# A change to a kernel

A Trainium2 kernel in raw Bass. Each change is traced through the code before it is run; then its result is given, and at the end why.

## The kernel

This version passes the check below. Parts that the changes do not touch are left out, as marked.

~~~python
from contextlib import ExitStack
import concourse.bass as bass
from concourse import mybir
F32 = mybir.dt.float32
I32 = mybir.dt.int32
ALU = mybir.AluOpType
ACT = mybir.ActivationFunctionType
AX_X = mybir.AxisListType.X
P = 128
UNROLL = 5
# ... lines 11 to 35 stand in the diff
    x_rows = x.rearrange("(p j) d -> p j d", j=J)
    out_rows = out.rearrange("(p j) d -> p j d", j=J)
    table_rows = table.rearrange("(p j) d -> p j d", j=J)
    with ExitStack() as ctx:
        def sb(name, shape, dt=F32):
            return ctx.enter_context(nc.sbuf_tensor(name, shape, dt))
        def ps(name, shape):
            return ctx.enter_context(nc.psum_tensor(name, shape, F32))
# ... lines 44 to 50 stand in the diff
        w_upd2_sb = sb("w_upd2_sb", [D, D])
        b_msg1_bc = sb("b_msg1_bc", [P, D])
        b_upd2_bc = sb("b_upd2_bc", [P, D])
        b_msg2_col = sb("b_msg2_col", [D, 1])
        b_upd1_col = sb("b_upd1_col", [D, 1])
        b_msg2_rep = sb("b_msg2_rep", [D, P])
        w_both = sb("w_both", [D, D])
# ... lines 58 to 99 stand in the diff
        dst_loaded = sem("dst_loaded")
        cols_loaded = sem("cols_loaded")
        x_loaded = [sem(f"x_loaded{k}") for k in range(UNROLL)]
        consts_made = sem("consts_made")
        iota_made = sem("iota_made")
        iota_moved = sem("iota_moved")
        prod_ready = sem("prod_ready")
        b_rep_made = sem("b_rep_made")
        both_made = sem("both_made")
        dve_step = sem("dve_step")
        bounds_made = sem("bounds_made")
        ranges_stored = sem("ranges_stored")
        base_loaded = sem("base_loaded")
# ... lines 113 to 119 left out
        h_made = sem("h_made")
        h_turned = sem("h_turned")
        h_t_made = sem("h_t_made")
        table_ready = sem("table_ready")
        update_ready = sem("update_ready")
        table_made = sem("table_made")
        update_made = sem("update_made")
        table_stored = [sem(f"table_stored{k}") for k in range(UNROLL)]
        pool_turns = sem("pool_turns")
        act_turns = sem("act_turns")
        index_loaded = [sem(f"index_loaded{k}") for k in range(UNROLL)]
        attr_loaded = [sem(f"attr_loaded{k}") for k in range(UNROLL)]
        gathered = [sem(f"gathered{k}") for k in range(UNROLL)]
        pre_ready = sem("pre_ready")
        summed = sem("summed")
        relued = sem("relued")
        masks_made = sem("masks_made")
        seg_ready = sem("seg_ready")
        accumulated = sem("accumulated")
        rel_made = sem("rel_made")
        wide_masks = sem("wide_masks")
        wide_ready = sem("wide_ready")
# ... lines 142 to 147 stand in the diff
        u_added = sem("u_added")
        u_relued = sem("u_relued")
# ... lines 150 to 156 stand in the diff
        block = ctx.enter_context(nc.Block())
        @block.sync
        def _(sp):
# ... lines 160 to 165 stand in the diff
            with sp.Fori(1, GBODIES) as i:
# ... lines 167 to 187 stand in the diff
            for k in range(UNROLL):
                load_res(0, k)
            with sp.Fori(1, GBODIES) as i:
                for k in range(UNROLL):
                    sp.wait_ge(out_stored[k], i * 16)
                    load_res(i, k)
        @block.gpsimd
        def _(pool):
            pool.memset(identity[:, :], 1.0).then_inc(pool_turns, 1)
            pool.wait_ge(pool_turns, 1)
# ... lines 198 to 211 stand in the diff
                for k in range(UNROLL):
                    pool.wait_ge(index_loaded[k], i * 16 + 16)
                    pool.sem_inc(pool_turns, 1)
                    for t in range(TILES):
                        pool.indirect_dma_start(rows[:, k, t, :], None, table,
                                                bass.IndirectOffsetOnAxis(index[:, k, t:t + 1], 0))\
                            .then_inc(gathered[k], 16)
            with pool.Fori(0, GBODIES) as i:
                for k in range(UNROLL):
                    pool.wait_ge(res_loaded[k], i * 16 + 16)
                    pool.tensor_tensor(x_res[:, k], x_res[:, k],
                                       b_upd2_bc[0:NP, :].unsqueeze(1).to_broadcast([NP, ROWS, D]), ALU.add)\
                        .then_inc(res_biased, 1)
        @block.tensor
        def _(pe):
# ... lines 227 to 245 stand in the diff
                for k in range(UNROLL):
                    if not last or k + 1 < UNROLL:
                        turn_h(i * UNROLL + (k + 1), (k + 1) % UNROLL)
                    node_products(i * UNROLL + k, k)
            turn_h(0, 0)
            with pe.Fori(0, GBODIES - 1) as i:
# ... lines 252 to 311 stand in the diff
                last.then_inc(o_ready, 1)
            def out_groups(i, last):
                for k in range(UNROLL):
                    if not last or k + 2 < UNROLL:
                        update_products(i * UNROLL + (k + 2), (k + 2) % UNROLL)
                    out_products(i * UNROLL + k, k)
            pe.wait_ge(edges_done, 1)
            update_products(0, 0)
            update_products(1, 1)
            with pe.Fori(0, GBODIES - 1) as i:
                out_groups(i, False)
            out_groups(GBODIES - 1, True)
        @block.scalar
        def _(act):
            for tile, source in W_LOADS:
                act.dma_start(tile, source).then_inc(w_loaded, 16)
            for credited in (h_made, u_relued, update_made, update_ready, h_turned, seg_ready, o_ready):
                act.sem_inc(credited, CREDIT)
            act.wait_ge(w_loaded, 16 * len(W_LOADS))
            act.wait_ge(consts_made, 2)
            def deviation(i):
                act.wait_ge(stats_made, i + 1)
                act.sem_inc(act_turns, 1)
                j = i * BLOCK
# ... lines 336 to 342 stand in the diff
                    last = act.activation(h[:, k, r, :], x_all[:, bass.ds(j, 1), :].rearrange("p a d -> p (a d)"),
# ... lines 344 to 350 stand in the diff
                               bias=b_upd1_col[:, :]).then_inc(update_made, 1)
            def node_groups(i, last):
                for k in range(UNROLL):
                    if not last or k + 2 < UNROLL:
                        if k + 2 == UNROLL:
                            act.wait_ge(scales_made, i + 2)
                            act.sem_inc(act_turns, 1)
                        normalise(i * UNROLL + (k + 2), (k + 2) % UNROLL)
                    if not last and k == 1:
                        deviation(i + 1)
                    update_out(i * UNROLL + k, k)
            deviation(0)
            act.wait_ge(scales_made, 1)
            normalise(0, 0)
            normalise(1, 1)
# ... lines 366 to 380 stand in the diff
                    if not last or k + 1 < UNROLL:
                        relu_u(i * UNROLL + (k + 1), (k + 1) % UNROLL)
                    store(i * UNROLL + k, k)
            relu_u(0, 0)
            with act.Fori(0, GBODIES - 1) as i:
                out_groups(i, False)
            out_groups(GBODIES - 1, True)
            for k in range(UNROLL):
                act.wait_ge(out_stored[k], 16 * GBODIES)
        @block.vector
# ... lines 391 to 396 stand in the diff
            dve.tensor_reduce(bounds[:, 1, :], dst_chunks, AX_X, ALU.max).then_inc(dve_step, 1)
            dve.wait_ge(bounds_made, 1)
            dve.wait_ge(dve_step, 1)
            dve.tensor_tensor(bounds[:, 2, :], bounds[:, 1, :], bounds[:, 0, :], ALU.subtract).then_inc(bounds_made, 1)
            def statistics(i, k):
                dve.wait_ge(x_loaded[k], i * 16 + 16)
                for r in range(ROWS):
                    j = (i * UNROLL + k) * ROWS + r
                    last = dve.bn_stats(stats[:, k * ROWS + r, :],
                                        x_all[:, bass.ds(j, 1), :].rearrange("p a d -> p (a d)"))
                last.then_inc(stats_taken, 1)
            def join_statistics(i):
                dve.wait_ge(stats_taken, i * UNROLL + UNROLL)
                _, mean_e, squares_e, _, mean_o, squares_o = (stats[:, :, q] for q in range(6))
                dve.tensor_tensor(mean_sum[:, :], mean_e, mean_o, ALU.add).then_inc(halves_joined, 1)
                dve.tensor_tensor(mean_gap[:, :], mean_e, mean_o, ALU.subtract).then_inc(halves_joined, 1)
                dve.tensor_tensor(squares[:, :], squares_e, squares_o, ALU.add).then_inc(halves_joined, 1)
                dve.wait_ge(halves_joined, i * 4 + 3)
                dve.tensor_tensor(mean_gap[:, :], mean_gap[:, :], mean_gap[:, :], ALU.mult).then_inc(halves_joined, 1)
                dve.wait_ge(halves_joined, i * 4 + 4)
                dve.scalar_tensor_tensor(squares[:, :], mean_gap[:, :], D / 4.0, squares[:, :], ALU.mult, ALU.add)\
                    .then_inc(stats_made, 1)
            def scales(i):
                dve.wait_ge(deviation_made, i + 1)
                block = rstd[:, bass.ds(i * BLOCK, BLOCK)]
                dve.reciprocal(block, block).then_inc(rstd_made, 1)
                dve.wait_ge(rstd_made, i + 1)
# ... lines 424 to 431 stand in the diff
                    dve.wait_ge(table_stored[k], i * 16)
                dve.wait_ge(table_ready, i * UNROLL + (k + 1))
                dve.tensor_tensor(table_out[:, k], seg[0:NP, k % 2, :].rearrange("p (r d) -> p r d", r=ROWS),
                                  b_msg1_bc[0:NP, :].unsqueeze(1).to_broadcast([NP, ROWS, D]), ALU.add)\
                    .then_inc(table_made, 1)
            def node_groups(i, first, last):
                between = {0: (0, 1, 2), 1: (3, 4)}
                for k in range(UNROLL):
                    if not last or k + 1 < UNROLL:
                        h_t_out(i * UNROLL + (k + 1), (k + 1) % UNROLL)
                    if not last:
                        for s in between.get(k, ()):
# ... lines 444 to 446 left out
                        if k == 2:
                            scales(i + 1)
                    table_rows_out(i, k, first)
            for k in range(UNROLL):
                statistics(0, k)
            join_statistics(0)
            scales(0)
            dve.wait_ge(w_loaded, 16 * len(W_LOADS))
            h_t_out(0, 0)
            node_groups(0, True, False)
            with dve.Fori(1, GBODIES - 1) as i:
                node_groups(i, False, False)
# ... lines 459 to 545 stand in the diff
            def out_groups(i, last):
                for k in range(UNROLL):
                    if not last or k + 1 < UNROLL:
                        add_update(i * UNROLL + (k + 1), (k + 1) % UNROLL)
                    add_residual(i * UNROLL + k, k)
            add_update(0, 0)
            with dve.Fori(0, GBODIES - 1) as i:
                out_groups(i, False)
            out_groups(GBODIES - 1, True)
def kernel(x, src, dst, edge_attr_64, L0_gnn_msg_w1, L0_gnn_msg_b1, L0_gnn_msg_w2, L0_gnn_msg_b2, L0_gnn_upd_w1,
           L0_gnn_upd_b1, L0_gnn_upd_w2, L0_gnn_upd_b2):
    import numpy as np
    import concourse.bacc as bacc
    from concourse.bass_utils import run_bass_kernel_spmd
    x, src, dst, attr = (np.asarray(a) for a in (x, src, dst, edge_attr_64))
# ... lines 561 to 563 left out
    e, k_attr = attr.shape
    chunks = e // CHUNK
    arrays = {
        "x": x,
        "src": src.reshape(chunks, TILES, P).transpose(0, 2, 1),
        "dst_rows": dst.reshape(chunks // UNROLL, UNROLL, CHUNK),
        "dst_cols": dst.reshape(chunks, TILES, P).transpose(2, 0, 1),
        "attr": attr.reshape(chunks, CHUNK, k_attr).transpose(0, 2, 1),
        "w_src": w1[:d], "w_attr": w1[d:], "b_msg1": b1.reshape(1, d), "w_msg2_t": w2.T, "b_msg2": b2.reshape(d, 1),
# ... lines 573 to 581 left out
~~~

## The check

Each version is built for the chip and then run in the instruction-level simulator with its race detector on. The run must end, and the outputs must be finite and agree with the reference within bounds. A version can fail by a data race, a semaphore race, a deadlock, NaN or inf, wrong values, a read of memory that it has not written, or a refusal by the build. The simulator fills memory that was never written with NaN and refuses most reads of bytes that still belong to an earlier tile.

## Change 1, to the kernel above

~~~diff
--- before.py
+++ after.py
@@ -11,25 +11,29 @@
 TILES = 5
 CHUNK = TILES * P
 WINDOW = 128
-WIDE = 512
+WIDE = 256
+EARLY = 15
 ROWS = 4
 EPS = 1e-5
-BACK = [1, 3, 2, 2, 2]
-CREDIT = 5
+BACK = [1, 2, 2, 2, 2]
+BACK_SIX = [2, 2, 2, 2, 2, 2]
+CREDIT = 6
+def after(step, back=0):
+    return step + (CREDIT + 1 - back)
 def gnn_layer(nc, x, src, dst_rows, dst_cols, attr, w_src, w_attr, b_msg1, w_msg2_t, b_msg2, w_node, w_agg, b_upd1,
               w_upd2, b_upd2, out):
     N, D = x.shape
     CHUNKS, K_ATTR, _ = attr.shape
-    BODIES = CHUNKS // UNROLL
+    BODIES = (CHUNKS - EARLY) // UNROLL
     NP = N // (ROWS * UNROLL * 5)
     J = N // NP
     GROUPS = J // ROWS
     GBODIES = GROUPS // UNROLL
     BLOCK = UNROLL * ROWS
     WINDOWS = -(-N // WIDE)
-    PADDED = WINDOWS * WIDE
+    PADDED = max(WINDOWS + 1, J * D // WIDE) * WIDE
     CP = dst_rows.shape[0]
-    assert D == P and CHUNKS % UNROLL == 0 and GROUPS % UNROLL == 0 and NP <= P and NP * J == N
+    assert D == P and CHUNKS % UNROLL == 0 and EARLY % UNROLL == 0 and EARLY < BODIES and GROUPS % UNROLL == 0 and NP <= P and NP * J == N
     assert N - 1 + WINDOW <= PADDED and J * D <= PADDED and CP * UNROLL == CHUNKS
     table = nc.dram_tensor("table", (N, D), F32, kind="Internal").ap()
     ranges = nc.dram_tensor("ranges", (2, CHUNKS), F32, kind="Internal").ap()
@@ -44,7 +48,7 @@
         def sem(name):
             return ctx.enter_context(nc.semaphore(name))
         w_src_sb = sb("w_src_sb", [D, D])
-        w_attr_sb = sb("w_attr_sb", [K_ATTR, D])
+        w_attr_sb = sb("w_attr_sb", [2 * K_ATTR, D])
         w_msg2_t_sb = sb("w_msg2_t_sb", [D, D])
         w_node_sb = sb("w_node_sb", [D, D])
         w_agg_sb = sb("w_agg_sb", [D, D])
@@ -58,42 +62,55 @@
         bias_both = sb("bias_both", [P, D])
         identity = sb("identity", [P, P])
         eps = sb("eps", [P, 1])
-        iota_sb = sb("iota_sb", [P, WIDE])
         sums = sb("sums", [P, PADDED])
         update = sb("update", [P, PADDED])
         x_all = sums[0:NP, 0:J * D].rearrange("p (j d) -> p j d", d=D)
-        dst_sb = sb("dst_sb", [P, CHUNKS, TILES], I32)
         dst_rel = sb("dst_rel", [P, CHUNKS, TILES])
+        dst_sb = dst_rel[:, :, :].bitcast(I32)
         bounds = sb("bounds", [CP, 3, UNROLL])
         base_bc = sb("base_bc", [P, CHUNKS])
-        span_row = sb("span_row", [1, CHUNKS])
-        base_row = sb("base_row", [1, CHUNKS], I32)
         span_max = sb("span_max", [1, 1])
         span_int = sb("span_int", [1, 1], I32)
         rel = sb("rel", [P, TILES])
         index = sb("index", [P, UNROLL, TILES], I32)
         rows = sb("rows", [P, UNROLL, TILES, D])
-        attrs = sb("attrs", [K_ATTR, UNROLL, CHUNK])
+        attr_space = sb("attr_space", [2 * K_ATTR, UNROLL * CHUNK])
+        attrs = attr_space[0:K_ATTR, :].rearrange("f (k e) -> f k e", k=UNROLL)
+        attrs_early = attr_space[K_ATTR:2 * K_ATTR, 0:CHUNK]
+        span_row = attr_space[K_ATTR:K_ATTR + 1, CHUNK:CHUNK + CHUNKS]
+        base_row = attr_space[K_ATTR:K_ATTR + 1, CHUNK + CHUNKS:CHUNK + 2 * CHUNKS].bitcast(I32)
         hidden = sb("hidden", [P, UNROLL, TILES * D])
-        masks = sb("masks", [P, TILES * WIDE])
-        mask = masks[:, 0:2 * TILES * WINDOW].rearrange("p (k t w) -> p k t w", k=2, t=TILES)
-        mask_wide = masks[:, :].rearrange("p (t w) -> p t w", t=TILES)
+        space = sb("space", [P, UNROLL * ROWS * D])
+        mask = space[:, 0:2 * TILES * WINDOW].rearrange("p (k t w) -> p k t w", k=2, t=TILES)
+        mask_wide = space[:, 0:TILES * WIDE].rearrange("p (t w) -> p t w", t=TILES)
+        h_early_t = space[:, 2 * CHUNK:3 * CHUNK]
+        h_early = space[:, 3 * CHUNK:4 * CHUNK].rearrange("p (t d) -> p t d", t=TILES)
         dst_chunks = hidden[0:CP].rearrange("p k f -> p (k f)").bitcast(I32).rearrange("p (k f) -> p k f", k=UNROLL)
+        index_early = sb("index_early", [P, EARLY, TILES], I32)
+        early = sb("early", [P, EARLY, TILES, D])
+        stats_early = sb("stats_early", [P, TILES, 6])
+        sum_early = sb("sum_early", [P, TILES])
+        gap_early = sb("gap_early", [P, TILES])
+        squares_early = sb("squares_early", [P, TILES])
+        rstd_early = sb("rstd_early", [P, TILES])
+        shift_early = sb("shift_early", [P, TILES])
         stats = sb("stats", [NP, BLOCK, 6])
         mean_sum = sb("mean_sum", [NP, BLOCK])
         mean_gap = sb("mean_gap", [NP, BLOCK])
         squares = sb("squares", [NP, BLOCK])
-        rstd = sb("rstd", [NP, J])
-        shift = sb("shift", [NP, J])
-        table_out = sb("table_out", [NP, UNROLL, ROWS, D])
+        rstd = attr_space[0:NP, CHUNK + 2 * CHUNKS:CHUNK + 2 * CHUNKS + J]
+        shift = attr_space[0:NP, CHUNK + 2 * CHUNKS + J:CHUNK + 2 * CHUNKS + 2 * J]
+        table_out = space[0:NP, :].rearrange("p (k r d) -> p k r d", k=UNROLL, r=ROWS)
+        iota_sb = space[:, 0:WIDE]
         x_res = table_out
         h = rows[0:NP, :, 0:ROWS, :]
         h_t = hidden[:, :, 0:ROWS * NP]
         u = h_t
         pre = ps("pre", [P, 2, 1024])
         seg = ps("seg", [P, 2, 512])
-        iota_ps = ps("iota_ps", [P, WIDE])
-        setup_ps = ps("setup_ps", [P, 2, P])
+        iota_ps = ps("iota_ps", [P, 512])
+        spare = ps("spare", [P, 512])
+        iota = iota_ps[:, 0:WIDE]
         bank = [pre[:, 0, 0:512], pre[:, 0, 512:1024], pre[:, 1, 0:512], pre[:, 1, 512:1024], iota_ps[:, :]]
         bank = [b[:, 0:ROWS * NP] for b in bank]
         w_loaded = sem("w_loaded")
@@ -142,6 +159,18 @@
         wide_added = sem("wide_added")
         sums_cleared = sem("sums_cleared")
         edges_done = sem("edges_done")
+        index_early_loaded = sem("index_early_loaded")
+        gathered_early = sem("gathered_early")
+        attr_early_loaded = sem("attr_early_loaded")
+        early_stats = sem("early_stats")
+        early_joined = sem("early_joined")
+        early_squares = sem("early_squares")
+        early_deviation = sem("early_deviation")
+        early_rstd = sem("early_rstd")
+        early_scales = sem("early_scales")
+        early_normal = sem("early_normal")
+        early_turned = sem("early_turned")
+        early_moved = sem("early_moved")
         res_loaded = [sem(f"res_loaded{k}") for k in range(UNROLL)]
         res_biased = sem("res_biased")
         u_ready = sem("u_ready")
@@ -150,7 +179,7 @@
         o_ready = sem("o_ready")
         o_made = sem("o_made")
         out_stored = [sem(f"out_stored{k}") for k in range(UNROLL)]
-        W_LOADS = [(w_src_sb[:, :], w_src), (w_attr_sb[:, :], w_attr), (w_msg2_t_sb[:, :], w_msg2_t),
+        W_LOADS = [(w_src_sb[:, :], w_src), (w_attr_sb[0:K_ATTR, :], w_attr), (w_attr_sb[K_ATTR:, :], w_attr), (w_msg2_t_sb[:, :], w_msg2_t),
                    (w_node_sb[:, :], w_node), (w_agg_sb[:, :], w_agg), (w_upd2_sb[:, :], w_upd2),
                    (b_msg1_bc[:, :], b_msg1.to_broadcast([P, D])), (b_upd2_bc[:, :], b_upd2.to_broadcast([P, D])),
                    (b_msg2_col[:, :], b_msg2), (b_upd1_col[:, :], b_upd1)]
@@ -160,6 +189,7 @@
             def load_x(i, k):
                 j = (i * UNROLL + k) * ROWS
                 sp.dma_start(x_all[:, bass.ds(j, ROWS), :], x_rows[:, bass.ds(j, ROWS), :]).then_inc(x_loaded[k], 16)
+            sp.dma_start(index_early[:, :, :], src[0:EARLY].rearrange("c p t -> p c t")).then_inc(index_early_loaded, 16)
             sp.dma_start(dst_chunks, dst_rows).then_inc(dst_loaded, 16)
             for k in range(UNROLL):
                 load_x(0, k)
@@ -167,21 +197,32 @@
                 for k in range(UNROLL):
                     sp.wait_ge(x_loaded[k], i * 16)
                     load_x(i, k)
-            sp.dma_start(dst_sb[:, :, :], dst_cols).then_inc(cols_loaded, 16)
+            sp.dma_start(dst_sb, dst_cols).then_inc(cols_loaded, 16)
             sp.wait_ge(bounds_made, 2)
             sp.dma_start(ranges[0].rearrange("(p k) -> p k", k=UNROLL), bounds[:, 0, :]).then_inc(ranges_stored, 16)
             sp.dma_start(ranges[1].rearrange("(p k) -> p k", k=UNROLL), bounds[:, 2, :]).then_inc(ranges_stored, 16)
             sp.wait_ge(ranges_stored, 32)
             sp.dma_start(base_bc[:, :], ranges[0:1, :].to_broadcast([P, CHUNKS])).then_inc(base_loaded, 16)
-            sp.dma_start(span_row[:, :], ranges[1:2, :]).then_inc(base_loaded, 16)
-            with sp.Fori(0, BODIES) as i:
-                for k in range(UNROLL):
-                    c = i * UNROLL + k
-                    sp.wait_ge(summed, c + 1)
+            sp.dma_start(span_row, ranges[1:2, :]).then_inc(base_loaded, 16)
+            with sp.Fori(0, GBODIES) as i:
+                for k in range(UNROLL):
+                    g = i * UNROLL + k
+                    sp.wait_ge(table_made, after(g))
+                    sp.dma_start(table_rows[:, bass.ds(g * ROWS, ROWS), :], table_out[:, k]).then_inc(table_stored[k], 16)
+            def load_chunks(i, n, steps):
+                for k in range(UNROLL):
+                    c = i * UNROLL + (k + EARLY)
+                    sp.wait_ge(summed, after(n + k, steps))
                     sp.dma_start(index[:, k, :], src[bass.ds(c, 1)].rearrange("a p t -> p (a t)"))\
                         .then_inc(index_loaded[k], 16)
                     sp.dma_start(attrs[:, k, :], attr[bass.ds(c, 1)].rearrange("a f e -> f (a e)"))\
                         .then_inc(attr_loaded[k], 16)
+            with sp.Fori(0, EARLY) as i:
+                load_chunks(i, i * (UNROLL + 1), UNROLL + 1)
+                sp.wait_ge(summed, after(i * (UNROLL + 1), 1))
+                sp.dma_start(attrs_early, attr[bass.ds(i, 1)].rearrange("a f e -> f (a e)")).then_inc(attr_early_loaded, 16)
+            with sp.Fori(EARLY, BODIES) as i:
+                load_chunks(i, i * UNROLL + EARLY, UNROLL)
             def load_res(i, k):
                 j = (i * UNROLL + k) * ROWS
                 sp.dma_start(x_res[:, k], x_rows[:, bass.ds(j, ROWS), :]).then_inc(res_loaded[k], 16)
@@ -198,14 +239,13 @@
             pool.affine_select(out=identity[:, :], in_=identity[:, :], compare_op=ALU.is_equal, fill=0.0, base=0,
                                pattern=[[-1, P]], channel_multiplier=1).then_inc(consts_made, 1)
             pool.memset(eps[:, :], EPS).then_inc(consts_made, 1)
-            pool.iota(iota_sb[:, :], pattern=[[1, WIDE]], base=0, channel_multiplier=0,
+            pool.iota(iota_sb, pattern=[[1, WIDE]], base=0, channel_multiplier=0,
                       allow_small_or_imprecise_dtypes=True).then_inc(iota_made, 1)
-            with pool.Fori(0, GBODIES) as i:
-                for k in range(UNROLL):
-                    g = i * UNROLL + k
-                    pool.wait_ge(table_made, g + CREDIT + 1)
-                    pool.sem_inc(pool_turns, 1)
-                    pool.dma_start(table_rows[:, bass.ds(g * ROWS, ROWS), :], table_out[:, k]).then_inc(table_stored[k], 16)
+            pool.wait_ge(index_early_loaded, 16)
+            for c in range(EARLY):
+                for t in range(TILES):
+                    pool.indirect_dma_start(early[:, c, t, :], None, x, bass.IndirectOffsetOnAxis(index_early[:, c, t:t + 1], 0))\
+                        .then_inc(gathered_early, 16)
             for k in range(UNROLL):
                 pool.wait_ge(table_stored[k], 16 * GBODIES)
             with pool.Fori(0, BODIES) as i:
@@ -227,19 +267,19 @@
             pe.wait_ge(w_loaded, 16 * len(W_LOADS))
             pe.wait_ge(consts_made, 2)
             def turn_h(g, k):
-                pe.wait_ge(h_made, g + CREDIT + 1)
-                pe.wait_ge(h_t_made, g + CREDIT + 1 - BACK[k])
+                pe.wait_ge(h_made, after(g))
+                pe.wait_ge(h_t_made, after(g, BACK[k]))
                 for r in range(ROWS):
                     last = pe.transpose(pre[:, k % 2, r * NP:(r + 1) * NP], h[:, k, r, :], identity[0:NP, 0:NP])
                 last.then_inc(h_turned, 1)
             def node_products(g, k):
-                pe.wait_ge(h_t_made, g + CREDIT + 1)
-                pe.wait_ge(table_made, g + CREDIT + 1 - BACK[k])
+                pe.wait_ge(h_t_made, after(g))
+                pe.wait_ge(table_made, after(g, BACK[k]))
                 for r in range(ROWS):
                     last = pe.matmul(seg[0:NP, k % 2, r * D:(r + 1) * D], h_t[:, k, r * NP:(r + 1) * NP],
                                      w_src_sb[:, :], start=True, stop=True)
                 last.then_inc(table_ready, 1)
-                pe.wait_ge(update_made, g + CREDIT + 1 - BACK[k])
+                pe.wait_ge(update_made, after(g, BACK[k]))
                 pe.matmul(pre[:, k % 2, 512:512 + ROWS * NP], w_node_sb[:, :], h_t[:, k, :],
                           start=True, stop=True).then_inc(update_ready, 1)
             def node_groups(i, last):
@@ -252,60 +292,94 @@
                 node_groups(i, False)
             node_groups(GBODIES - 1, True)
             pe.wait_ge(b_rep_made, 1)
-            pe.matmul(setup_ps[:, 0, :], w_msg2_t_sb[:, :], w_agg_sb[:, :], start=True, stop=True)
-            pe.matmul(setup_ps[:, 1, :], b_msg2_rep[:, :], w_agg_sb[:, :], start=True, stop=True).then_inc(prod_ready, 1)
-            def attr_products(i, k):
+            pe.matmul(spare[:, 0:D], w_msg2_t_sb[:, :], w_agg_sb[:, :], start=True, stop=True)
+            pe.matmul(spare[:, D:2 * D], b_msg2_rep[:, :], w_agg_sb[:, :], start=True, stop=True).then_inc(prod_ready, 1)
+            def attr_products(i, n, k, back):
                 pe.wait_ge(attr_loaded[k], i * 16 + 16)
-                pe.wait_ge(summed, i * UNROLL + (k + CREDIT + 1 - BACK[k]))
+                pe.wait_ge(summed, after(n + k, back[k]))
                 for t in range(TILES):
-                    last = pe.matmul(pre[:, k % 2, t * D:(t + 1) * D], attrs[:, k, t * P:(t + 1) * P], w_attr_sb[:, :],
-                                     start=True, stop=True)
+                    last = pe.matmul(pre[:, k % 2, t * D:(t + 1) * D], attrs[:, k, t * P:(t + 1) * P],
+                                     w_attr_sb[0:K_ATTR, :], start=True, stop=True)
                 last.then_inc(pre_ready, 1)
-            def segment_sums(i, k):
-                pe.wait_ge(masks_made, i * UNROLL + (k + 1))
-                pe.wait_ge(accumulated, i * UNROLL + (k + CREDIT + 1 - BACK[k]))
+            def early_products(i, n):
+                pe.wait_ge(attr_early_loaded, i * 16 + 16)
+                pe.wait_ge(early_moved, i * 2 + 2)
+                pe.wait_ge(summed, after(n + UNROLL, 2))
+                for t in range(TILES):
+                    pe.matmul(pre[:, UNROLL % 2, t * D:(t + 1) * D], attrs_early[:, t * P:(t + 1) * P],
+                              w_attr_sb[K_ATTR:, :], start=True, stop=False)
+                    last = pe.matmul(pre[:, UNROLL % 2, t * D:(t + 1) * D], h_early_t[:, t * P:(t + 1) * P],
+                                     w_src_sb[:, :], start=False, stop=True)
+                last.then_inc(pre_ready, 1)
+            def turn_early(i, k):
+                if k == 2:
+                    pe.wait_ge(early_normal, i + 1)
+                    for t in range(TILES - 1):
+                        last = pe.transpose(spare[:, t * P:(t + 1) * P], h_early[:, t, :], identity[:, :])
+                    last.then_inc(early_turned, 1)
+                if k == 3:
+                    pe.wait_ge(early_moved, i * 2 + 1)
+                    pe.transpose(spare[:, 0:P], h_early[:, TILES - 1, :], identity[:, :]).then_inc(early_turned, 1)
+            def hidden_slot(k):
+                return k if k < UNROLL else 2
+            def segment_sums(n, k, back):
+                pe.wait_ge(masks_made, n + (k + 1))
+                pe.wait_ge(accumulated, after(n + k, back[k]))
                 for t in range(TILES):
                     pe.matmul(seg[:, k % 2, WINDOW:2 * WINDOW], bias_both[:, :], mask[:, k % 2, t, :],
                               start=(t == 0), stop=(t == TILES - 1))
-                pe.wait_ge(relued, i * UNROLL + (k + 1))
+                pe.wait_ge(relued, n + (k + 1))
                 for t in range(TILES):
-                    last = pe.matmul(seg[:, k % 2, 0:WINDOW], hidden[:, k, t * D:(t + 1) * D], mask[:, k % 2, t, :],
-                                     start=(t == 0), stop=(t == TILES - 1))
+                    last = pe.matmul(seg[:, k % 2, 0:WINDOW], hidden[:, hidden_slot(k), t * D:(t + 1) * D],
+                                     mask[:, k % 2, t, :], start=(t == 0), stop=(t == TILES - 1))
                 last.then_inc(seg_ready, 1)
-            def wide_sums(i, k, w):
-                pe.wait_ge(relued, i * UNROLL + (k + 1))
-                pe.wait_ge(wide_masks, (i * UNROLL + k) * WINDOWS + w + 1)
-                for t in range(TILES):
-                    pe.matmul(seg[:, 0, :], hidden[:, k, t * D:(t + 1) * D], mask_wide[:, t, :], start=(t == 0), stop=(t == TILES - 1))
-                for t in range(TILES):
-                    last = pe.matmul(seg[:, 1, :], bias_both[:, :], mask_wide[:, t, :],
-                                     start=(t == 0), stop=(t == TILES - 1))
-                last.then_inc(wide_ready, 1)
+            def wide_sums(n, k):
+                with pe.Fori(0, WINDOWS) as w:
+                    pe.wait_ge(relued, n + (k + 1))
+                    pe.wait_ge(wide_masks, (n + k) * WINDOWS + w + 1)
+                    for t in range(TILES):
+                        pe.matmul(seg[:, 0, 0:WIDE], hidden[:, hidden_slot(k), t * D:(t + 1) * D], mask_wide[:, t, :],
+                                  start=(t == 0), stop=(t == TILES - 1))
+                    for t in range(TILES):
+                        last = pe.matmul(seg[:, 1, 0:WIDE], bias_both[:, :], mask_wide[:, t, :],
+                                         start=(t == 0), stop=(t == TILES - 1))
+                    last.then_inc(wide_ready, 1)
+            def edge_steps(i, n, steps, wide):
+                back = BACK if steps == UNROLL else BACK_SIX
+                for k in range(steps):
+                    if k < UNROLL:
+                        attr_products(i, n, k, back)
+                    else:
+                        early_products(i, n)
+                    if wide:
+                        wide_sums(n, k)
+                    elif k > 0:
+                        segment_sums(n, k - 1, back)
+                    if steps > UNROLL:
+                        turn_early(i, k)
+                if not wide:
+                    segment_sums(n, steps - 1, back)
+            def edge_loops(wide):
+                with pe.Fori(0, EARLY) as i:
+                    edge_steps(i, i * (UNROLL + 1), UNROLL + 1, wide)
+                with pe.Fori(EARLY, BODIES) as i:
+                    edge_steps(i, i * UNROLL + EARLY, UNROLL, wide)
             pe.wait_ge(both_made, 2)
-            pe.wait_ge(update_made, GROUPS + CREDIT)
+            pe.wait_ge(update_made, after(GROUPS - 1))
             pe.wait_ge(span_known, 1)
             span = pe.value_load(span_int[0:1, 0:1], min_val=0, max_val=N)
             with pe.If(span < WINDOW):
-                with pe.Fori(0, BODIES) as i:
-                    for k in range(UNROLL):
-                        attr_products(i, k)
-                        if k > 0:
-                            segment_sums(i, k - 1)
-                    segment_sums(i, UNROLL - 1)
+                edge_loops(wide=False)
             with pe.Else():
-                with pe.Fori(0, BODIES) as i:
-                    for k in range(UNROLL):
-                        attr_products(i, k)
-                        with pe.Fori(0, WINDOWS) as w:
-                            wide_sums(i, k, w)
+                edge_loops(wide=True)
             def update_products(g, k):
-                pe.wait_ge(u_added, g + 1)
+                pe.wait_ge(u_added, after(g, UNROLL))
                 pe.matmul(bank[k], w_both[:, :],
                           sums[:, 0:N].rearrange("f (p j) -> f j p", j=J)[:, bass.ds(g * ROWS, ROWS), :],
                           start=True, stop=True).then_inc(u_ready, 1)
             def out_products(g, k):
-                pe.wait_ge(u_relued, g + CREDIT + 1)
-                pe.wait_ge(o_made, g + CREDIT + 1 - BACK[k])
+                pe.wait_ge(u_relued, after(g))
+                pe.wait_ge(o_made, after(g, BACK[k]))
                 for r in range(ROWS):
                     last = pe.matmul(seg[0:NP, k % 2, r * D:(r + 1) * D], u[:, k, r * NP:(r + 1) * NP], w_upd2_sb[:, :],
                                      start=True, stop=True)
@@ -336,7 +410,7 @@
                 act.activation(rstd[:, bass.ds(j, BLOCK)], squares[:, :], ACT.Sqrt,
                                scale=1.0 / D, bias=eps[0:NP, :]).then_inc(deviation_made, 1)
             def normalise(g, k):
-                act.wait_ge(h_turned, g + 1)
+                act.wait_ge(h_turned, after(g, UNROLL))
                 act.sem_inc(act_turns, 1)
                 for r in range(ROWS):
                     j = g * ROWS + r
@@ -344,7 +418,7 @@
                                           ACT.Relu, scale=rstd[:, bass.ds(j, 1)], bias=shift[:, bass.ds(j, 1)])
                 last.then_inc(h_made, 1)
             def update_out(g, k):
-                act.wait_ge(update_ready, g + CREDIT + 1)
+                act.wait_ge(update_ready, after(g))
                 act.sem_inc(act_turns, 1)
                 act.activation(update[:, 0:N].rearrange("f (p j) -> f j p", j=J)[:, bass.ds(g * ROWS, ROWS), :],
                                pre[:, k % 2, 512:512 + ROWS * NP].rearrange("f (r p) -> f r p", r=ROWS), ACT.Identity,
@@ -366,15 +440,34 @@
             with act.Fori(0, GBODIES - 1) as i:
                 node_groups(i, False)
             node_groups(GBODIES - 1, True)
-            with act.Fori(0, BODIES) as i:
-                for k in range(UNROLL):
-                    act.wait_ge(summed, i * UNROLL + (k + CREDIT + 1))
-                    act.activation(hidden[:, k, :], hidden[:, k, :], ACT.Relu).then_inc(relued, 1)
+            def relu_hidden(n, k):
+                slot = k if k < UNROLL else 2
+                act.wait_ge(summed, after(n + k))
+                act.activation(hidden[:, slot, :], hidden[:, slot, :], ACT.Relu).then_inc(relued, 1)
+            def early_h(i, k):
+                if k == 0:
+                    act.wait_ge(early_squares, i + 1)
+                    act.activation(rstd_early[:, :], squares_early[:, :], ACT.Sqrt, scale=1.0 / D, bias=eps[:, :])\
+                        .then_inc(early_deviation, 1)
+                if k == 1:
+                    act.wait_ge(early_scales, i + 1)
+                    act.sem_inc(act_turns, 1)
+                    for t in range(TILES):
+                        last = act.activation(h_early[:, t, :], early[:, bass.ds(i, 1), t, :].rearrange("p a d -> p (a d)"),
+                                              ACT.Relu, scale=rstd_early[:, t:t + 1], bias=shift_early[:, t:t + 1])
+                    last.then_inc(early_normal, 1)
+            with act.Fori(0, EARLY) as i:
+                for k in range(UNROLL + 1):
+                    relu_hidden(i * (UNROLL + 1), k)
+                    early_h(i, k)
+            with act.Fori(EARLY, BODIES) as i:
+                for k in range(UNROLL):
+                    relu_hidden(i * UNROLL + EARLY, k)
             def store(g, k):
-                act.wait_ge(o_made, g + CREDIT + 1)
+                act.wait_ge(o_made, after(g))
                 act.dma_start(out_rows[:, bass.ds(g * ROWS, ROWS), :], x_res[:, k]).then_inc(out_stored[k], 16)
             def relu_u(g, k):
-                act.wait_ge(u_added, g + CREDIT + 1)
+                act.wait_ge(u_added, after(g))
                 act.activation(u[:, k], u[:, k], ACT.Relu).then_inc(u_relued, 1)
             def out_groups(i, last):
                 for k in range(UNROLL):
@@ -391,6 +484,8 @@
         def _(dve):
             for credited in (summed, accumulated, h_t_made, table_made, u_added, o_made):
                 dve.sem_inc(credited, CREDIT)
+            dve.wait_ge(iota_made, 1)
+            dve.tensor_copy(iota, iota_sb).then_inc(iota_moved, 1)
             dve.memset(update[:, N:PADDED], 0.0)
             dve.wait_ge(dst_loaded, 16)
             dve.tensor_reduce(bounds[:, 0, :], dst_chunks, AX_X, ALU.min).then_inc(bounds_made, 1)
@@ -424,8 +519,8 @@
                 dve.scalar_tensor_tensor(shift[:, bass.ds(i * BLOCK, BLOCK)], mean_sum[:, :], -0.5, block,
                                          ALU.mult, ALU.mult).then_inc(scales_made, 1)
             def h_t_out(g, k):
-                dve.wait_ge(h_turned, g + CREDIT + 1)
-                dve.wait_ge(update_ready, g + 1)
+                dve.wait_ge(h_turned, after(g))
+                dve.wait_ge(update_ready, after(g, UNROLL))
                 dve.tensor_copy(h_t[:, k, :], pre[:, k % 2, 0:ROWS * NP]).then_inc(h_t_made, 1)
             def table_rows_out(i, k, first):
                 if not first:
@@ -459,87 +554,129 @@
             node_groups(GBODIES - 1, False, True)
             dve.tensor_copy(b_msg2_rep[:, :], b_msg2_col[:, 0:1].to_broadcast([D, P])).then_inc(b_rep_made, 1)
             dve.wait_ge(base_loaded, 32)
-            dve.tensor_copy(base_row[:, :], base_bc[0:1, :]).then_inc(dve_step, 1)
-            dve.tensor_reduce(span_max[:, :], span_row[:, :], AX_X, ALU.max).then_inc(dve_step, 1)
+            dve.tensor_copy(base_row, base_bc[K_ATTR:K_ATTR + 1, :]).then_inc(dve_step, 1)
+            dve.tensor_reduce(span_max[:, :], span_row, AX_X, ALU.max).then_inc(dve_step, 1)
             dve.wait_ge(dve_step, 3)
             dve.tensor_copy(span_int[:, :], span_max[:, :]).then_inc(span_known, 1)
-            dve.wait_ge(h_made, GROUPS + CREDIT)
+            dve.wait_ge(h_made, after(GROUPS - 1))
             dve.memset(sums[:, :], 0.0).then_inc(sums_cleared, 1)
             dve.wait_ge(cols_loaded, 16)
-            dve.tensor_tensor(dst_rel[:, :, :], dst_sb[:, :, :],
+            dve.tensor_tensor(dst_rel[:, :, :], dst_sb,
                               base_bc[:, :].unsqueeze(2).to_broadcast([P, CHUNKS, TILES]), ALU.subtract)\
                 .then_inc(dve_step, 1)
-            def sum_rows(i, k):
-                dve.wait_ge(gathered[k], i * (16 * TILES) + 16 * TILES)
-                dve.wait_ge(pre_ready, i * UNROLL + (k + 1))
-                dve.tensor_tensor(hidden[:, k, :], pre[:, k % 2, 0:TILES * D],
-                                  rows[:, k].rearrange("p t d -> p (t d)"), ALU.add).then_inc(summed, 1)
-            def make_masks(i, k):
-                dve.wait_ge(seg_ready, i * UNROLL + (k + CREDIT + 1 - BACK[k]))
-                c = i * UNROLL + k
-                dve.tensor_tensor(mask[:, k % 2], iota_ps[:, 0:WINDOW].unsqueeze(1).to_broadcast([P, TILES, WINDOW]),
+            def sum_rows(i, n, k):
+                dve.wait_ge(pre_ready, n + (k + 1))
+                if k < UNROLL:
+                    dve.wait_ge(gathered[k], i * (16 * TILES) + 16 * TILES)
+                    dve.tensor_tensor(hidden[:, k, :], pre[:, k % 2, 0:TILES * D],
+                                      rows[:, k].rearrange("p t d -> p (t d)"), ALU.add).then_inc(summed, 1)
+                else:
+                    dve.tensor_tensor(hidden[:, 2, :].rearrange("p (t d) -> p t d", t=TILES),
+                                      pre[:, k % 2, 0:TILES * D].rearrange("p (t d) -> p t d", t=TILES),
+                                      b_msg1_bc[:, :].unsqueeze(1).to_broadcast([P, TILES, D]), ALU.add)\
+                        .then_inc(summed, 1)
+            def early_rows(i, k):
+                if k == 0:
+                    for t in range(TILES):
+                        last = dve.bn_stats(stats_early[:, t, :], early[:, bass.ds(i, 1), t, :].rearrange("p a d -> p (a d)"))
+                    last.then_inc(early_stats, 1)
+                    dve.wait_ge(early_stats, i + 1)
+                    _, mean_e, squares_e, _, mean_o, squares_o = (stats_early[:, :, q] for q in range(6))
+                    dve.tensor_tensor(sum_early[:, :], mean_e, mean_o, ALU.add).then_inc(early_joined, 1)
+                    dve.tensor_tensor(gap_early[:, :], mean_e, mean_o, ALU.subtract).then_inc(early_joined, 1)
+                    dve.tensor_tensor(squares_early[:, :], squares_e, squares_o, ALU.add).then_inc(early_joined, 1)
+                    dve.wait_ge(early_joined, i * 4 + 3)
+                    dve.tensor_tensor(gap_early[:, :], gap_early[:, :], gap_early[:, :], ALU.mult).then_inc(early_joined, 1)
+                    dve.wait_ge(early_joined, i * 4 + 4)
+                    dve.scalar_tensor_tensor(squares_early[:, :], gap_early[:, :], D / 4.0, squares_early[:, :],
+                                             ALU.mult, ALU.add).then_inc(early_squares, 1)
+                if k == 1:
+                    dve.wait_ge(early_deviation, i + 1)
+                    dve.reciprocal(rstd_early[:, :], rstd_early[:, :]).then_inc(early_rstd, 1)
+                    dve.wait_ge(early_rstd, i + 1)
+                    dve.scalar_tensor_tensor(shift_early[:, :], sum_early[:, :], -0.5, rstd_early[:, :],
+                                             ALU.mult, ALU.mult).then_inc(early_scales, 1)
+                if k == 3:
+                    dve.wait_ge(early_turned, i * 2 + 1)
+                    dve.tensor_copy(h_early_t[:, 0:(TILES - 1) * P], spare[:, 0:(TILES - 1) * P]).then_inc(early_moved, 1)
+                if k == 4:
+                    dve.wait_ge(early_turned, i * 2 + 2)
+                    dve.tensor_copy(h_early_t[:, (TILES - 1) * P:TILES * P], spare[:, 0:P]).then_inc(early_moved, 1)
+            def make_masks(c, n, k, back):
+                dve.wait_ge(seg_ready, after(n + k, back[k]))
+                dve.tensor_tensor(mask[:, k % 2], iota[:, 0:WINDOW].unsqueeze(1).to_broadcast([P, TILES, WINDOW]),
                                   dst_rel[:, bass.ds(c, 1), :].rearrange("p a t -> p (a t)").unsqueeze(2)
                                   .to_broadcast([P, TILES, WINDOW]), ALU.is_equal).then_inc(masks_made, 1)
-            def accumulate(i, k):
-                base = dve.value_load(base_row[0:1, bass.ds(i * UNROLL + k, 1)], min_val=0, max_val=N - 1)
-                dve.wait_ge(seg_ready, i * UNROLL + (k + CREDIT + 1))
-                dve.wait_ge(accumulated, i * UNROLL + (k + CREDIT))
+            def accumulate(c, n, k):
+                base = dve.value_load(base_row[0:1, bass.ds(c, 1)], min_val=0, max_val=N - 1)
+                dve.wait_ge(seg_ready, after(n + k))
+                dve.wait_ge(accumulated, after(n + k, 1))
                 for total, part in ((sums, 0), (update, WINDOW)):
                     columns = total[:, bass.ds(base, WINDOW)]
                     last = dve.tensor_tensor(columns, seg[:, k % 2, part:part + WINDOW], columns, ALU.add)
                 last.then_inc(accumulated, 1)
-            def accumulate_wide(n, w):
-                dve.wait_ge(wide_ready, n + 1)
-                for total, part in ((sums, 0), (update, 1)):
-                    columns = total[:, bass.ds(w * WIDE, WIDE)]
-                    last = dve.tensor_tensor(columns, seg[:, part, :], columns, ALU.add)
-                last.then_inc(wide_added, 1)
+            def accumulate_wide(c, n, k):
+                dve.tensor_scalar(rel[:, :], dst_rel[:, bass.ds(c, 1), :].rearrange("p a t -> p (a t)"),
+                                  base_bc[:, bass.ds(c, 1)], None, ALU.add).then_inc(rel_made, 1)
+                with dve.Fori(0, WINDOWS) as w:
+                    m = (n + k) * WINDOWS + w
+                    dve.wait_ge(rel_made, m + n + (k + 1))
+                    dve.tensor_tensor(mask_wide, iota.unsqueeze(1).to_broadcast([P, TILES, WIDE]),
+                                      rel[:, :].unsqueeze(2).to_broadcast([P, TILES, WIDE]), ALU.is_equal)\
+                        .then_inc(wide_masks, 1)
+                    dve.wait_ge(wide_masks, m + 1)
+                    dve.tensor_scalar(rel[:, :], rel[:, :], -float(WIDE), None, ALU.add).then_inc(rel_made, 1)
+                    dve.wait_ge(wide_ready, m + 1)
+                    for total, part in ((sums, 0), (update, 1)):
+                        columns = total[:, bass.ds(w * WIDE, WIDE)]
+                        last = dve.tensor_tensor(columns, seg[:, part, 0:WIDE], columns, ALU.add)
+                    last.then_inc(wide_added, 1)
+                    dve.wait_ge(wide_added, m + 1)
+            def edge_steps(i, n, steps, wide):
+                back = BACK if steps == UNROLL else BACK_SIX
+                def chunk(k):
+                    return i * UNROLL + (k + EARLY) if k < UNROLL else i
+                for k in range(steps):
+                    if not wide:
+                        make_masks(chunk(k), n, k, back)
+                    sum_rows(i, n, k)
+                    if steps > UNROLL:
+                        early_rows(i, k)
+                    if wide:
+                        accumulate_wide(chunk(k), n, k)
+                    elif k > 0:
+                        accumulate(chunk(k - 1), n, k - 1)
+                if not wide:
+                    accumulate(chunk(steps - 1), n, steps - 1)
+            def edge_loops(wide):
+                with dve.Fori(0, EARLY) as i:
+                    edge_steps(i, i * (UNROLL + 1), UNROLL + 1, wide)
+                with dve.Fori(EARLY, BODIES) as i:
+                    edge_steps(i, i * UNROLL + EARLY, UNROLL, wide)
             dve.wait_ge(prod_ready, 1)
-            dve.tensor_copy(w_both[:, :], setup_ps[:, 0, :]).then_inc(both_made, 1)
-            dve.tensor_copy(bias_both[:, :], setup_ps[:, 1, :]).then_inc(both_made, 1)
-            dve.wait_ge(update_made, GROUPS + CREDIT)
-            dve.wait_ge(iota_made, 1)
-            dve.tensor_copy(iota_ps[:, :], iota_sb[:, :]).then_inc(iota_moved, 1)
+            dve.tensor_copy(w_both[:, :], spare[:, 0:D]).then_inc(both_made, 1)
+            dve.tensor_copy(bias_both[:, :], spare[:, D:2 * D]).then_inc(both_made, 1)
+            dve.wait_ge(update_made, after(GROUPS - 1))
             dve.wait_ge(span_known, 1)
             dve.wait_ge(sums_cleared, 1)
             dve.wait_ge(iota_moved, 1)
             dve.wait_ge(dve_step, 4)
+            dve.wait_ge(gathered_early, 16 * EARLY * TILES)
             span = dve.value_load(span_int[0:1, 0:1], min_val=0, max_val=N)
             with dve.If(span < WINDOW):
-                with dve.Fori(0, BODIES) as i:
-                    for k in range(UNROLL):
-                        make_masks(i, k)
-                        sum_rows(i, k)
-                        if k > 0:
-                            accumulate(i, k - 1)
-                    accumulate(i, UNROLL - 1)
+                edge_loops(wide=False)
             with dve.Else():
-                with dve.Fori(0, BODIES) as i:
-                    for k in range(UNROLL):
-                        sum_rows(i, k)
-                        c = i * UNROLL + k
-                        dve.tensor_copy(rel[:, :], dst_sb[:, bass.ds(c, 1), :].rearrange("p a t -> p (a t)"))\
-                            .then_inc(rel_made, 1)
-                        with dve.Fori(0, WINDOWS) as w:
-                            n = c * WINDOWS + w
-                            dve.wait_ge(rel_made, n + c + 1)
-                            dve.tensor_tensor(mask_wide, iota_ps[:, :].unsqueeze(1).to_broadcast([P, TILES, WIDE]),
-                                              rel[:, :].unsqueeze(2).to_broadcast([P, TILES, WIDE]), ALU.is_equal)\
-                                .then_inc(wide_masks, 1)
-                            dve.wait_ge(wide_masks, n + 1)
-                            dve.tensor_scalar(rel[:, :], rel[:, :], -float(WIDE), None, ALU.add).then_inc(rel_made, 1)
-                            accumulate_wide(n, w)
-                            dve.wait_ge(wide_added, n + 1)
+                edge_loops(wide=True)
             dve.drain().then_inc(edges_done, 1)
             def add_update(g, k):
                 dve.wait_ge(u_ready, g + 1)
-                dve.wait_ge(o_ready, g + 1)
+                dve.wait_ge(o_ready, after(g, UNROLL))
                 dve.tensor_tensor(u[:, k].rearrange("f (r p) -> f r p", r=ROWS),
                                   bank[k].rearrange("f (r p) -> f r p", r=ROWS),
                                   update[:, 0:N].rearrange("f (p j) -> f j p", j=J)[:, bass.ds(g * ROWS, ROWS), :],
                                   ALU.add).then_inc(u_added, 1)
             def add_residual(g, k):
-                dve.wait_ge(o_ready, g + CREDIT + 1)
+                dve.wait_ge(o_ready, after(g))
                 dve.wait_ge(res_biased, g + 1)
                 dve.tensor_tensor(x_res[:, k], seg[0:NP, k % 2, :].rearrange("p (r d) -> p r d", r=ROWS),
                                   x_res[:, k], ALU.add).then_inc(o_made, 1)
~~~

### Trace

1. The diff, hunk by hunk.
- Constants: WIDE 512 to 256, EARLY = 15, BACK[1] 3 to 2, BACK_SIX, CREDIT 5 to 6, `after(step, back) = step + 7 - back`; BODIES and PADDED redefined.
- Buffers: w_attr_sb doubled in partitions; dst_sb aliases dst_rel; attr_space holds attrs, attrs_early, span_row, base_row, rstd, shift; `space` holds mask, mask_wide, h_early, h_early_t, table_out/x_res, iota_sb; setup_ps becomes `spare`.
- Semaphores: twelve `early_*` names.
- SP: loads index_early, stores the table, loads chunks in steps of six, then five.
- Pool: table stores leave; 75 early gathers from x arrive.
- PE, ACT, DVE: edge loops of six steps for 15 bodies, then five steps.

2. Sizes. src is [chunks, P, TILES]. N, CHUNKS and K_ATTR are not printed. The name edge_attr_64 and the slice `attr_space[NP:]`-style use suggest K_ATTR = 64, so 2*K_ATTR = 128. `CP * UNROLL == CHUNKS` with CP <= 128. NP = N/100. PSUM: pre takes 4 banks, seg 2, iota_ps 1, spare 1: eight banks of 2 KiB, full and legal.

3. Do rstd and shift, at `attr_space[0:NP, 640 + 2*CHUNKS : ...]`, overlap anything live? attrs uses partitions 0..63, columns 0..3199; rstd uses partitions 0..NP-1 over columns from 640+2*CHUNKS. attrs loads begin after what? SP issues `load_chunks(0, 0, 6)` after `wait_ge(summed, after(k, 6))` = k+1, met by credit 6 for k up to 4. Before it, SP waits `table_made, after(g)` for every group, so the last table_made is reached. table_made needs h_t_made, hence h_turned, hence h_made of the last normalise, the last reader of rstd and shift. That closes the ACT readers. DVE `scales` writers precede too.

4. span_row and base_row sit on partition 64, columns 640..640+2*CHUNKS; attrs_early on partitions 64..127, columns 0..639. attrs stops at partition 63. rstd starts at column 640+2*CHUNKS. No byte is shared. base_row is written by `tensor_copy(base_row, base_bc[K_ATTR:K_ATTR+1, :])`, both on partition 64; base_bc is broadcast to all partitions. `value_load(base_row[0:1, ...])` reads it after `dve_step >= 4`. Start partition 64 is a legal quadrant.

5. `space`: 2560 floats per partition. iota_sb is columns 0..255 on all partitions; table_out[:,0] writes columns 0..511. DVE copies iota_sb to iota at its start, before table_rows_out on the same queue; is the copy finished reading before the later write? `iota_moved` is not waited on until later. Between them stand `dve.wait_ge(bounds_made,1)`, many DVE instructions and waits on their own completions such as `stats_taken`, incremented by later DVE instructions on a FIFO engine, so DVE's own waits order the two.

6. mask, columns 0..1279, replaces table_out while SP stores may still read it. make_masks runs first on DVE after the waits on update_made, span_known, sums_cleared, iota_moved, dve_step 4 and `gathered_early`. None is table_stored. Which line holds make_masks behind the stores? make_masks(0) waits `seg_ready, after(0, 2)` = 5, met by credit 6. Columns 0..639 hold table_out[:,0] and part of [:,1]. The last trip's stores, `table_stored[k]` = 16*GBODIES, are waited on by Pool before its chunk gathers only. DVE waits `table_stored[k], i*16` for the last trip i = GBODIES-1, which covers stores up to trip GBODIES-2. The final store of table_out[:,0] on SP is issued after table_made of group GROUPS-5.

7. Is there an indirect chain? `gathered_early` counts Pool's early gathers, issued before Pool's wait on table_stored, so it says nothing of stores. base_loaded precedes the stores. cols_loaded is a DMA issued before them. update_made after(GROUPS-1) follows from PE and ACT work, not from the store. So nothing printed orders the first make_masks write of space[:, 0:640] after the last read of table_out[:,0] and [:,1] by the store DMA. The sum_rows that follows does wait for `gathered[k]`, which is behind table_stored, but it comes after `make_masks(chunk(0), n, 0, back)` in edge_steps.

8. Could omitted lines close it? Lines 444 to 446 sit inside node_groups with `for s in between.get(k, ())`, evidently statistics and join_statistics calls. Lines 113 to 119 are semaphore declarations. The DVE stretch from `node_groups(GBODIES - 1, False, True)` through the edge loop is fully in the diff, b_rep copy to span value_load, and holds no table_stored wait. In the old kernel masks was a separate buffer, so no wait was needed there.

9. How would it run? The last store of group GROUPS-5 through GROUPS-1 on a DMA queue needs about 2 µs. After the last table_made DVE does b_msg2_rep, a memset of sums, dst_rel, and waits for prod_ready and 75 gathers. The gathers may well end late, but a race detector judges ordering, not timing. A mask write of columns 0..639 on partitions 0..NP-1 against the DMA read of columns 0..511 ([:,0]) and 512..1023 ([:,1]) is unordered.

10. Is DVE ordered through SP by another route? SP's attr loads are issued after issuing the stores, not after their completion, and DVE waits pre_ready only in sum_rows, after the mask. In wide mode sum_rows comes first, with `gathered[k]`, so that branch is closed; the ordinary branch is not.

11. Remaining places. x_res reloads into space: SP `load_res(0, k)` has lines before it, and only waits on the last load_chunks wait, `summed` after(n+k, 5), printed lines between being unchanged context `for k in range(UNROLL): load_res(0, k)`. The printed SP stream goes from `load_chunks(i, i * UNROLL + EARLY, UNROLL)` to `load_res(0, k)` with no wait on edges_done. On the last trip, with n the step at which that body starts, the last wait is `summed >= after(n+4, 5)` = n+6, meaning n steps really summed, the end of the previous body. SP then writes x_res[:,0..4], columns 0..2559 of space on partitions 0..NP-1, while DVE is still to make the five masks of the last body in columns 0..1279 and PE to read them. Those steps need gathers and matmuls, so the overlap is met on practically every schedule. Before the change `masks` and `table_out` were separate tensors and this early load was harmless.

12. Other checks. Six-step hidden slot 2 at k=5: sum_rows(5) overwrites slot 2 after `accumulate(3)` has waited seg_ready for step 3, which covers segment_sums(2); closed. early_products accumulates start/stop pairs per column range one after the other in a bank, with none interleaved; closed. PE transposes into spare for k=3 wait early_moved 2i+1, so the earlier copy has read it; closed. h_early is rewritten in trip i+1 after early_scales, which DVE reaches behind its early_turned waits; closed. attr_early and attr chunk indices give 15 + 5*BODIES chunks in all; closed. w_attr_sb[K_ATTR:] and attrs_early share partitions 64..127; closed.

13. Forecast. Two unordered overlaps in `space`: the mask write against the last table stores, possible, and the residual load against the last body's masks, nearly certain. The race detector should report an SBUF data race before any value comparison; wrong values would be the later symptom.

Verdict before the run: it fails with a data race (chance of passing: 4 in 100).

### Result

The version failed with a data race.

~~~text
RaceCondition: Single-core race (core 0)
WRITE(space) without proper synchronization with prior op READ(space) that updates table_stored0 to 80, but this WRITE only waited on table_stored0 >= 64. The prior op is SDMA packets on HWDGE queue of SP (qSPDynamicHW) engines 0,1,2,3,4 (#52 on engine 0).
Prior Instruction I-151 :  SP DMACopy out=[dt.float32@table_set:R[SP_tmp_149][[12800, 125], [1, 512]], R64[SP_bcreg1_lo:SP_bcreg1_hi]] in=[dt.float32@space_set:[[2560, 125], [1, 512]], R64[SP_bcreg1_lo:SP_bcreg1_hi]] queue=qSPDynamicHW mode=Copy oob_is_err=True cce_op=AluOpType.bypass single_packet=False ant_dge_precooked=True  update:S[table_stored0]+=16
Current Instruction I-3163 : DVE TensorTensor out=[dt.float32@space_set:[[2560, 128], [1, 640]]] in=[dt.float32@iota_ps_set:[[512, 128], [0, 5], [1, 128]], dt.float32@dst_rel_set:R[DVE_tmp_3172][[3125, 128], [1, 5], [0, 128]]] op=AluOpType.is_equal  update:S[masks_made]++1
~~~

## Trying a fix

Steps 6 and 7 found it: table_stored0 waited to 64, SP's last store raises it to 80, and the masks_made write follows. DVE must await the final counts. Step 11's sibling, the residual load into space, needs edges_done; both waits belong before the overwriting stage.

~~~diff
--- before.py
+++ after.py
@@ -227,4 +227,5 @@
                 j = (i * UNROLL + k) * ROWS
                 sp.dma_start(x_res[:, k], x_rows[:, bass.ds(j, ROWS), :]).then_inc(res_loaded[k], 16)
+            sp.wait_ge(edges_done, 1)
             for k in range(UNROLL):
                 load_res(0, k)
@@ -663,4 +664,6 @@
             dve.wait_ge(dve_step, 4)
             dve.wait_ge(gathered_early, 16 * EARLY * TILES)
+            for k in range(UNROLL):
+                dve.wait_ge(table_stored[k], 16 * GBODIES)
             span = dve.value_load(span_int[0:1, 0:1], min_val=0, max_val=N)
             with dve.If(span < WINDOW):
~~~

All table stores now finish before any mask or early row enters space, in both branches. SP loads residuals only after DVE has accumulated the last segment, which follows PE's last mask read. Neither wait closes a cycle: the stores need no edge work, and edge work needs no residual. No count or space changes. The remaining risk is an early-step fault that this race hid; the slot and credit arithmetic closes on recounting, so passing is likely. Chance of passing: 84 in 100.

The patched version passed the check.

The run confirms that the two waits together pass the check; neither hunk was tested alone, and the patched version was not run on a chip. The patch cures both overlaps with real waits and leaves the merged buffers in place. It gives up the residual loads' overlap with the edge stage. For `x_res[:, 3]` and `x_res[:, 4]`, columns 1536..2559, that is more order than the last bodies' masks in columns 0..1279 need.

## Why change 1 failed

The rule is in the Trainium skill's overview and DMA pages: engines are independent, and only the full count of a DMA's semaphore shows that it has finished. Before the change no wait was needed, because `masks` and `table_out` were separate tensors and neither write could reach the other's bytes.

The residual load falls under the same rule from the other side: a DMA may be issued into bytes only behind a wait that covers, directly or through a chain of waits, every earlier read and write of them by another engine. `edges_done` does so.

On a chip. A chip is exposed too: mask values can reach `table` if the store is late. How often that would happen is not run.

The trace in hindsight. Steps 6 and 7 decided it: the DVE wait that stops at trip GBODIES-2's stores, the `seg_ready` wait met by credit, and no indirect chain. The run settles step 8's doubt, which rested on left-out lines.

Step 2 is false in a quote: "`attr_space[NP:]`-style use" does not occur; the code has `attr_space[0:NP, ...]` and `attr_space[K_ATTR:2 * K_ATTR, ...]`. K_ATTR = 64 is not printed, but the message supports it: `table_out` and `rstd` cover the same NP partitions, the store reads 125 of them, and `attr_space` has at most 128, so K_ATTR is 63 or 64. The matmul operands that start at partition K_ATTR leave only 64, since such a start must be 0, 32, 64 or 96. Step 1 is loose on names: there are twelve new semaphores, but `index_early_loaded`, `gathered_early` and `attr_early_loaded` do not begin with `early_`.

Step 11's second fault holds by count: `after(n + 4, 5)` is n+6, less credit 6 leaves n steps summed, with the last body's five masks still to come. Its effect was not run, since the first race stopped the failing version. The patched version closes it with `sp.wait_ge(edges_done, 1)`.

To carry over. When buffers that were separate tensors are merged into one, check for each new writer, a DMA load included, that it is ordered after the last use of the old contents, as by a wait, direct or through a chain, or an explicit drain; in this kernel waits do this also where DVE overwrites what its own earlier instruction read. A per-trip wait that lags one trip leaves the final store uncovered.
